# A change to a kernel

A Trainium2 kernel in Tile for eight cores. Each change is traced through the code before it is run; then its result is given, and at the end why.

## The inputs

From the reference program:

~~~python
kernel_name = 'mk_seq_preln_d1_jaxref_r8_5134b7'
~~~

The reference program's inputs, by name, type and shape, before any split over the cores:

~~~text
L0_attn_x: bfloat16 [4, 1024, 128]
L0_attn_time_decay: bfloat16 [128]
L0_attn_time_mix_k: bfloat16 [1, 1, 128]
L0_attn_time_mix_v: bfloat16 [1, 1, 128]
L0_attn_time_mix_r: bfloat16 [1, 1, 128]
L0_attn_Wk: bfloat16 [128, 128]
L0_attn_Wv: bfloat16 [128, 128]
L0_attn_Wr: bfloat16 [128, 128]
L0_attn_Wo: bfloat16 [128, 128]
L0_attn_ln_g: bfloat16 [128]
L0_attn_ln_b: bfloat16 [128]
L0_ffn_ew: bfloat16 [6, 3]
L0_ffn_act_w: bfloat16 [6]
L0_ffn_We: bfloat16 [20, 128, 128]
L0_ffn_be: bfloat16 [20, 128]
L0_ffn_Wq: bfloat16 [6, 128, 128]
L0_ffn_Wk: bfloat16 [6, 128, 128]
L0_ffn_Wv: bfloat16 [6, 128, 128]
L0_ffn_Wo: bfloat16 [6, 128, 128]
L0_ffn_ln_g: bfloat16 [128]
L0_ffn_ln_b: bfloat16 [128]
~~~

## The kernel

This version passes the check below.

~~~python
import concourse.bass as bass
import concourse.tile as tile
from concourse import mybir
from concourse.masks import make_identity
FP = mybir.dt.float32
BF = mybir.dt.bfloat16
ACT = mybir.ActivationFunctionType
ALU = mybir.AluOpType
AX = mybir.AxisListType
NN = 6
GROUPS = [list(range(8))]
def input_shard_spec():
    return {"L0_attn_x": (("core_a", "core_b"), None, None)}
def edges():
    out, lind = [], 0
    for c in range(NN):
        n = min(c + 1, 5)
        s = c - n
        out.append((lind + n - 1, lind, lind + n // 2, c - 1, s, s + n // 2))
        lind += n
    return out
def kernel(tc, ins, outs):
    nc = tc.nc
    out = outs[0]
    V, S, G, T = nc.vector, nc.scalar, nc.gpsimd, nc.tensor
    E = edges()
    pid = nc.partition_id()
    half = pid % 2
    peer = nc.s_assert_within(pid + 1 - half - half, 0, 7)
    from contextlib import ExitStack
    with ExitStack() as st:
        cp = st.enter_context(tc.tile_pool(name="const", bufs=1))
        fr = ExitStack()
        fp = fr.enter_context(tc.tile_pool(name="front", bufs=1))
        S.preload_act_table_set("natural_log_exp_and_others")
        idb = cp.tile([128, 128], BF, name="idb")
        make_identity(nc, idb[:])
        xt = cp.tile([128, 8, 128], BF, name="xt")
        xsrc = ins["L0_attn_x"][0].rearrange("(t p) f -> p t f", p=128)
        w4 = fp.tile([128, 4, 128], BF, name="w4")
        vec = fp.tile([32, 128], BF, name="vec")
        V.memset(vec[:], 0.0)
        for i in range(2):
            nc.scalar.dma_start(out=xt[:, 4 * i : 4 * i + 4, :], in_=xsrc[:, 4 * i : 4 * i + 4, :])
        for i, n in ((0, "Wk"), (2, "Wr")):
            nc.scalar.dma_start(out=w4[:, i, :], in_=ins["L0_attn_" + n][:, :])
        nc.sync.dma_start(out=vec[4:5, :], in_=ins["L0_attn_ln_g"][None, :])
        nc.sync.dma_start(out=vec[5:6, :], in_=ins["L0_attn_ln_b"][None, :])
        nc.sync.dma_start(out=vec[0:1, :], in_=ins["L0_attn_time_mix_k"][0])
        nc.sync.dma_start(out=vec[2:3, :], in_=ins["L0_attn_time_mix_r"][0])
        nc.gpsimd.dma_start(out=vec[1:2, :], in_=ins["L0_attn_time_mix_v"][0])
        nc.gpsimd.dma_start(out=w4[:, 1, :], in_=ins["L0_attn_Wv"][:, :])
        nc.gpsimd.dma_start(out=vec[3:4, :], in_=ins["L0_attn_time_decay"][None, :])
        nc.gpsimd.dma_start(out=vec[6:26, :], in_=ins["L0_ffn_be"][:, :])
        nc.gpsimd.dma_start(out=w4[:, 3, :], in_=ins["L0_attn_Wo"][:, :])
        ew_b = fp.tile([128, 18], BF, name="ew_b")
        nc.gpsimd.dma_start(out=ew_b[:], in_=ins["L0_ffn_ew"].rearrange("c k -> (c k)").partition_broadcast(128))
        aw_b = fp.tile([128, 6], BF, name="aw_b")
        nc.gpsimd.dma_start(out=aw_b[:], in_=ins["L0_ffn_act_w"][:].partition_broadcast(128))
        We = fp.tile([128, 20, 128], BF, name="We")
        Wq = fp.tile([128, NN, 128], BF, name="Wq")
        Wk = fp.tile([128, NN, 128], BF, name="Wk")
        Wv = fp.tile([128, NN, 128], BF, name="Wv")
        Wo = fp.tile([128, NN, 128], BF, name="Wo")
        WoR = fp.tile([128, NN, 2, 128], BF, name="WoR")
        G.memset(WoR[:], 0.0)
        wesrc = ins["L0_ffn_We"].rearrange("e i o -> i e o")
        nc.sync.dma_start(out=We[:, 0:3, :], in_=wesrc[:, 0:3, :])
        for t_, n in ((Wq, "Wq"), (Wk, "Wk"), (Wv, "Wv")):
            nc.sync.dma_start(out=t_[:], in_=ins["L0_ffn_" + n].rearrange("c i o -> i c o"))
        nc.sync.dma_start(out=We[:, 3:10, :], in_=wesrc[:, 3:10, :])
        nc.sync.dma_start(out=We[:, 10:20, :], in_=wesrc[:, 10:20, :])
        nc.sync.dma_start(out=Wo[:], in_=ins["L0_ffn_Wo"].rearrange("c i o -> i c o"))
        for j in range(4):
            for g in range(2):
                r0 = 64 * g + 16 * j
                nc.sync.dma_start(
                    out=WoR[32 * j : 32 * j + 16, :, g, :],
                    in_=ins["L0_ffn_Wo"][:, r0 : r0 + 16, :].rearrange("c d o -> d c o"),
                )
        gln = cp.tile([128, 128], BF, name="gln")
        nc.gpsimd.dma_start(out=gln[:], in_=ins["L0_ffn_ln_g"][:].partition_broadcast(128))
        bln = cp.tile([128, 128], BF, name="bln")
        nc.gpsimd.dma_start(out=bln[:], in_=ins["L0_ffn_ln_b"][:].partition_broadcast(128))
        kone = cp.tile([128, 1], FP, name="kone")
        V.memset(kone[:], 0.0)
        for j in range(4):
            V.memset(kone[32 * j : 32 * j + 1, :], 1.0)
        zT = fp.tile([128, 1025], BF, name="zT")
        V.memset(zT[:, 0:1], 0.0)
        ones1 = cp.tile([1, 128], BF, name="ones1")
        V.memset(ones1[:], 1.0)
        onesw = cp.tile([1, 512], BF, name="onesw")
        V.memset(onesw[:], 1.0)
        warmt = cp.tile([128, 512], BF, name="warmt")
        V.memset(warmt[:], 0.0)
        hT = cp.tile([128, 1024], BF, name="hT")
        x1 = cp.tile([128, 8, 128], FP, name="x1")
        x1o = cp.tile([128, 4, 128], FP, name="x1o")
        Cqk = cp.tile([128, NN, 2, 2, 128], BF, name="Cqk")
        Cv = cp.tile([128, NN, 128], BF, name="Cv")
        WoS = cp.tile([128, NN, 128], BF, name="WoS")
        WoP = cp.tile([128, NN, 2, 128], BF, name="WoP")
        WeS = cp.tile([128, NN, 128], BF, name="WeS")
        qbr = cp.tile([1, NN, 2, 128], BF, name="qbr")
        nb = cp.tile([128, NN], FP, name="nb")
        nbrow = cp.tile([1, 128], BF, name="nbrow")
        kaug = [[cp.tile([128, 1024], BF, name=f"ka{c}_{g}") for g in range(2)] for c in range(NN)]
        vaug = [cp.tile([128, 8, 8, 32], BF, name=f"va{c}") for c in range(NN)]
        sel = cp.tile([128, 4, 32], BF, name="sel")
        mw = [[cp.tile([128, 2, 4, 32], BF, name=f"mw{a}{g}") for g in range(2)] for a in range(2)]
        Wqa = cp.tile([128, NN, 2, 4, 32], BF, name="Wqa")
        Wka = cp.tile([128, NN, 2, 4, 32], BF, name="Wka")
        Wvs = cp.tile([128, NN, 128], BF, name="Wvs")
        WeT = cp.tile([128, 16, 128], BF, name="WeT")
        colsb = cp.tile([128, 32], BF, name="colsb")
        nbe = cp.tile([128, NN], FP, name="nbe")
        bv = cp.tile([128, NN], BF, name="bv")
        nb5 = cp.tile([128, 1], BF, name="nb5")
        used = sorted({e for r in E for e in r[:3]})
        slot_of = {e: i for i, e in enumerate(used)}
        def weT(e):
            return WeT[:, slot_of[e], :]
        with tc.tile_pool(name="fps", bufs=4, space=bass.MemoryType.PSUM) as pp, tc.tile_pool(
            name="fps1", bufs=2, space=bass.MemoryType.PSUM
        ) as pp1:
            mv1 = fp.tile([128, 8, 2], FP, name="mv1")
            rs1 = fp.tile([128, 8], FP, name="rs1")
            z = [[fp.tile([128, 128], BF, name=f"z{t}") for t in range(4 * i, 4 * i + 4)] for i in range(2)]
            ek = fp.tile([128, 1024], FP, name="ek")
            kv = fp.tile([128, 1024], FP, name="kv")
            er = fp.tile([128, 1024], FP, name="er")
            den = fp.tile([128, 1024], FP, name="den")
            num = fp.tile([128, 1024], FP, name="num")
            gg = fp.tile([128, 1024], BF, name="gg")
            h = [[fp.tile([128, 128], BF, name=f"h{t}") for t in range(4 * i, 4 * i + 4)] for i in range(2)]
            mv2 = fp.tile([128, 8, 2], FP, name="mv2")
            rs2 = fp.tile([128, 8], FP, name="rs2")
            nm1 = fp.tile([128, 8], FP, name="nm1")
            nm2 = fp.tile([128, 8], FP, name="nm2")
            eps1 = 1e-5
            cols = fp.tile([128, 32], FP, name="cols")
            tmc = fp.tile([128, 3], FP, name="tmc")
            td = fp.tile([128, 1], FP, name="td")
            wm = [[fp.tile([128, 128], BF, name=f"wm{i}{x}") for x in range(2)] for i in range(3)]
            wT = fp.tile([128, 4, 128], BF, name="wT")
            def warm(n):
                p_ = pp1.tile([128, 512], FP, name="wm_p", tag="t")
                for _ in range(n):
                    T.matmul(p_[:], warmt[:, 0:128], warmt[:], start=True, stop=True)
            def stats(src, mv, rstd, hf, k1, k0):
                stt = fp.tile([128, 4, 6], FP, name="bnst", bufs=4)
                lo = 4 * hf
                for i in range(4):
                    V.bn_stats(stt[:, i, :], src(i))
                for i in range(4):
                    V.bn_aggr(mv[:, lo + i, :], stt[:, i, :])
                V.tensor_scalar(rstd[:, lo : lo + 4], mv[:, lo : lo + 4, 1], k1, k0, op0=ALU.mult, op1=ALU.add)
                S.activation(rstd[:, lo : lo + 4], rstd[:, lo : lo + 4], ACT.Ln)
                S.activation(rstd[:, lo : lo + 4], rstd[:, lo : lo + 4], ACT.Exp, scale=-0.5)
            def normalise(dst, src, mv, rstd, nm, hf, on_act):
                lo = 4 * hf
                if on_act:
                    V.scalar_tensor_tensor(
                        nm[:, lo : lo + 4], mv[:, lo : lo + 4, 0], -1.0, rstd[:, lo : lo + 4], op0=ALU.mult, op1=ALU.mult
                    )
                for i in range(4):
                    t = lo + i
                    if i not in on_act:
                        V.tensor_scalar(
                            dst[hf][i][:], src(i), mv[:, t, 0:1], rstd[:, t : t + 1], op0=ALU.subtract, op1=ALU.mult
                        )
                    else:
                        S.activation(
                            dst[hf][i][:], src(i), ACT.Identity, bias=nm[:, t : t + 1], scale=rstd[:, t : t + 1]
                        )
            def xsl(hf):
                return lambda i: xt[:, 4 * hf + i, :]
            def zp_t(hf):
                zp = pp1.tile([128, 4, 128], BF, name="zp", tag="t")
                for i in range(4):
                    T.transpose(zp[:, i, :], z[hf][i][:], idb[:])
                return zp
            def zT_evac(hf, zp):
                S.activation(
                    zT[:, 1 + 512 * hf : 513 + 512 * hf],
                    zp[:].rearrange("p t f -> p (t f)"),
                    ACT.Identity,
                    bias=cols[:, 5:6],
                    scale=cols[:, 4:5],
                )
            ps = {}
            def kvr(hf):
                for i in (0, 2, 1):
                    p_ = ps[hf, i] = pp.tile([128, 512], FP, name="pkvr", tag="m")
                    T.matmul(p_[:], wm[i][0][:], zT[:, 1 + 512 * hf : 513 + 512 * hf], start=True, stop=False)
                    T.matmul(p_[:], wm[i][1][:], zT[:, 512 * hf : 512 + 512 * hf], start=False, stop=True)
            def half_of(hf):
                return slice(512 * hf, 512 * hf + 512)
            def exps(hf):
                sl = half_of(hf)
                S.activation(ek[:, sl], ps[hf, 0][:], ACT.Exp)
                S.activation(er[:, sl], ps[hf, 2][:], ACT.Exp, scale=-1.0)
            tdb = td[:, 0:1].to_broadcast([128, 512])
            def den_part(hf):
                sl = half_of(hf)
                init = 0.0 if hf == 0 else den[:, 511:512]
                V.tensor_tensor_scan(den[:, sl], tdb, ek[:, sl], init, op0=ALU.mult, op1=ALU.add)
                V.tensor_scalar(er[:, sl], er[:, sl], 1.0, 1e18, op0=ALU.add, op1=ALU.min)
                V.scalar_tensor_tensor(er[:, sl], den[:, sl], 1e-8, er[:, sl], op0=ALU.add, op1=ALU.mult)
                S.activation(er[:, sl], er[:, sl], ACT.Ln)
                S.activation(er[:, sl], er[:, sl], ACT.Exp, scale=-1.0)
            def num_part(hf):
                sl = half_of(hf)
                init = 0.0 if hf == 0 else num[:, 511:512]
                V.tensor_tensor(out=kv[:, sl], in0=ps[hf, 1][:], in1=ek[:, sl], op=ALU.mult)
                V.tensor_tensor_scan(num[:, sl], tdb, kv[:, sl], init, op0=ALU.mult, op1=ALU.add)
            yps = {}
            def wo_part(hf):
                sl = half_of(hf)
                V.tensor_tensor(out=gg[:, sl], in0=num[:, sl], in1=er[:, sl], op=ALU.mult)
                yp = yps[hf] = pp.tile([128, 4, 128], FP, name="yp", tag="m")
                for i in range(4):
                    t = 4 * hf + i
                    T.matmul(yp[:, i, :], idb[:], xt[:, t, :], start=True, stop=False)
                    T.matmul(yp[:, i, :], gg[:, 128 * t : 128 * t + 128], wT[:, 3, :], start=False, stop=True)
            def ysl(hf):
                return lambda i: yps[hf][:, i, :]
            def hT_part(hf):
                hp = pp1.tile([128, 4, 128], BF, name="hp", tag="t")
                for i in range(4):
                    T.transpose(hp[:, i, :], h[hf][i][:], idb[:])
                off = half * 512 if hf == 0 else 512 - half * 512
                V.tensor_copy(hT[:, bass.ds(off, 512)], hp[:].rearrange("p t f -> p (t f)"))
            ew = fp.tile([128, 6, 3], FP, name="ew")
            ewq = fp.tile([128, 6], FP, name="ewq")
            aw = fp.tile([128, 6], FP, name="aw")
            def prep_cols():
                cols_p = pp1.tile([128, 32], BF, name="cols_p", tag="t")
                T.transpose(cols_p[:], vec[:, :], idb[0:32, 0:32])
                V.tensor_copy(cols[:], cols_p[:])
                V.tensor_scalar(tmc[:], cols[:, 0:3], -1.0, 1.0, op0=ALU.mult, op1=ALU.add)
                S.activation(td[:], cols[:, 3:4], ACT.Exp)
            def prep_w():
                wT_p = pp1.tile([128, 4, 128], BF, name="wT_p", tag="t")
                for i in (0, 2, 1, 3):
                    T.transpose(wT_p[:, i, :], w4[:, i, :], idb[:])
                V.tensor_copy(wT[:], wT_p[:])
                for i in (0, 2, 1):
                    V.tensor_scalar(wm[i][0][:], wT[:, i, :], cols[:, i : i + 1], None, op0=ALU.mult)
                    V.tensor_scalar(wm[i][1][:], wT[:, i, :], tmc[:, i : i + 1], None, op0=ALU.mult)
            def scaled(c):
                for a_, w_, s_ in ((Wqa, Wq, ewq[:, c : c + 1]), (Wka, Wk, ew[:, c, 1:2])):
                    G.tensor_scalar(
                        a_[:, c].rearrange("p g j e -> p (g j) e")[:, :, 1:17],
                        w_[:, c].rearrange("p (gj d) -> p gj d", d=16),
                        s_,
                        1.0,
                        op0=ALU.mult,
                        op1=ALU.mult,
                    )
                G.tensor_scalar(Wvs[:, c, :], Wv[:, c, :], ew[:, c, 2:3], 1.0, op0=ALU.mult, op1=ALU.mult)
            def we_t(i0, n):
                wp = pp1.tile([128, 4, 128], BF, name="wp", tag="t")
                for i in range(n):
                    T.transpose(wp[:, i, :], We[:, used[i0 + i], :], idb[:])
                S.copy(WeT[:, i0 : i0 + n, :], wp[:, 0:n, :])
            def comp_qk_mm(p_, c):
                T.matmul(p_[:, 0:256], weT(E[c][0]), Wqa[:, c].rearrange("p g j e -> p (g j e)"), start=True, stop=True)
                T.matmul(p_[:, 256:512], weT(E[c][1]), Wka[:, c].rearrange("p g j e -> p (g j e)"), start=True, stop=True)
            def qb_mm(p_, c0):
                for i in range(2):
                    T.matmul(
                        p_[:, 256 * i : 256 * i + 256],
                        colsb[:, 6 + E[c0 + i][0] : 7 + E[c0 + i][0]],
                        Wqa[:, c0 + i].rearrange("p g j e -> p (g j e)"),
                        start=True,
                        stop=True,
                    )
            def cv_mm(p_, c0, n):
                for i in range(n):
                    T.matmul(
                        p_[:, 128 * i : 128 * i + 128], weT(E[c0 + i][2]), Wvs[:, c0 + i, :], start=True, stop=True
                    )
            def comp_qk(c):
                p_ = pp.tile([128, 512], FP, name="cq_p", tag="m")
                comp_qk_mm(p_, c)
                S.copy(Cqk[:, c].rearrange("p q g e -> p (q g e)"), p_[:])
            G.memset(Wqa[:], 0.0)
            G.memset(Wka[:], 0.0)
            ET = mybir.EngineType
            with tc.manual_schedule(engines={ET.PE, ET.Activation, ET.DVE}):
                warm(6)
                for hf in range(2):
                    stats(xsl(hf), mv1, rs1, hf, 1.0 + eps1, eps1 * eps1)
                prep_cols()
                normalise(z, xsl(0), mv1, rs1, nm1, 0, (1,))
                prep_w()
                zp0 = zp_t(0)
                zT_evac(0, zp0)
                normalise(z, xsl(1), mv1, rs1, nm1, 1, (1, 3))
                zp1 = zp_t(1)
                kvr(0)
                exps(0)
                zT_evac(1, zp1)
                V.tensor_copy(ew[:].rearrange("p c k -> p (c k)"), ew_b[:])
                V.tensor_scalar(ewq[:], ew[:, :, 0], 0.25, None, op0=ALU.mult)
                V.tensor_copy(aw[:], aw_b[:])
                V.tensor_copy(colsb[:], cols[:])
                den_part(0)
                num_part(0)
                kvr(1)
                exps(1)
                for c in range(NN):
                    scaled(c)
                wo_part(0)
                den_part(1)
                we_t(0, 3)
                we_t(3, 4)
                comp_qk(0)
                num_part(1)
                stats(ysl(0), mv2, rs2, 0, 1.0, 1e-5)
                wo_part(1)
                qb_p = pp.tile([1, 512], FP, name="qb_p", tag="m")
                qb_mm(qb_p, 0)
                S.copy(qbr[:, 0:2].rearrange("p c g e -> p (c g e)"), qb_p[:])
                normalise(h, ysl(0), mv2, rs2, nm2, 0, ())
                comp_qk(1)
                hT_part(0)
                stats(ysl(1), mv2, rs2, 1, 1.0, 1e-5)
                S.copy(x1[:, 0:4, :], yps[0][:])
                we_t(7, 4)
                comp_qk(2)
                we_t(11, 4)
                normalise(h, ysl(1), mv2, rs2, nm2, 1, ())
                warm(5)
                hT_part(1)
                S.copy(x1[:, 4:8, :], yps[1][:])
                cv_p = pp.tile([128, 512], FP, name="cv_p", tag="m")
                cv_mm(cv_p, 0, 4)
                S.copy(Cv[:, 0:4, :], cv_p[:].rearrange("p (c e) -> p c e", c=4))
            for j in range(4):
                G.tensor_copy(sel[:, j, :], idb[:, 32 * j + 16 : 32 * j + 17].to_broadcast([128, 32]))
            for a in range(2):
                for g in range(2):
                    G.memset(mw[a][g][:], 0.0)
            G.memset(vaug[0][:, :, :, 16:32].rearrange("p k h e -> p (k h) e"), 0.0)
            G.memset(vaug[0][:, :, :, 16:17].rearrange("p k h e -> p (k h) e"), 1.0)
            for c in range(NN):
                G.tensor_scalar(WoS[:, c, :], Wo[:, c, :], aw[:, c : c + 1], 1.0, op0=ALU.mult, op1=ALU.mult)
                G.tensor_scalar(
                    WoP[:, c].rearrange("p g o -> p (g o)"),
                    WoR[:, c].rearrange("p g o -> p (g o)"),
                    aw[:, c : c + 1],
                    1.0,
                    op0=ALU.mult,
                    op1=ALU.mult,
                )
                G.tensor_scalar(WeS[:, c, :], We[:, E[c][0], :], ew[:, c, 0:1], 1.0, op0=ALU.mult, op1=ALU.mult)
            for c in range(1, NN):
                G.memset(vaug[c][:, :, :, 16:32].rearrange("p k h e -> p (k h) e"), 0.0)
                G.memset(vaug[c][:, :, :, 16:17].rearrange("p k h e -> p (k h) e"), 1.0)
            G.tensor_copy(x1o[:], x1[:, bass.ds(half * 4, 4), :])
            for c in range(NN):
                G.tensor_scalar(
                    nbe[:, c : c + 1], cols[:, 6 + E[c][0] : 7 + E[c][0]], ew[:, c, 0:1], 1.0, op0=ALU.mult, op1=ALU.mult
                )
        fr.close()
        wk = st.enter_context(tc.tile_pool(name="work", bufs=2, reuse_waits="tile"))
        natp = st.enter_context(tc.tile_pool(name="natp", bufs=2, space=bass.MemoryType.PSUM, reuse_waits="tile"))
        stp = st.enter_context(tc.tile_pool(name="stp", bufs=3, space=bass.MemoryType.PSUM, reuse_waits="tile"))
        cxp = st.enter_context(tc.tile_pool(name="cxp", bufs=1, space=bass.MemoryType.PSUM, reuse_waits="tile"))
        own = {(-1, a): hT[:, 256 * a : 256 * a + 256] for a in range(2)}
        oth = {(-1, a): hT[:, 512 + 256 * a : 768 + 256 * a] for a in range(2)}
        for c in range(NN - 1):
            for a in range(2):
                own[c, a] = cp.tile([128, 256], BF, name=f"own{c}{a}")[:]
                if c < 3:
                    oth[c, a] = cp.tile([128, 256], BF, name=f"oth{c}{a}")[:]
        def src(n, q):
            return own[n, q] if q < 2 else oth[n, q - 2]
        cb = cxp.tile([128, 2, 256], FP, name="cb")
        qa, qm, pts, cns, rds, cts = {}, {}, {}, {}, {}, {}
        def make_k(c, g, b, with_box=False):
            n = E[c][4]
            box = []
            def pe():
                p_ = stp.tile([128, 512], FP, name="kp", tag="sp")
                box.append(p_)
                if n == -1:
                    T.matmul(p_[:], Cqk[:, c, 1, g, :], hT[:, 512 * b : 512 * b + 512], start=True, stop=True)
                else:
                    for i in range(2):
                        T.matmul(
                            p_[:, 256 * i : 256 * i + 256], Cqk[:, c, 1, g, :], src(n, 2 * b + i), start=True, stop=True
                        )
            return (pe, lambda: S.add(kaug[c][g][:, 512 * b : 512 * b + 512], box[0][:], kone[:, 0:1])) + (
                (box,) if with_box else ()
            )
        def make_v(c, qs):
            n = E[c][5]
            box = []
            def pe():
                p_ = stp.tile([128, len(qs), 2, 128], FP, name="vp", tag="sp")
                box.append(p_)
                for x, q in enumerate(qs):
                    for i in range(2):
                        T.matmul(
                            p_[:, x, i, :], src(n, q)[:, 128 * i : 128 * i + 128], Cv[:, c, :], start=True, stop=True
                        )
            def act():
                S.copy(
                    vaug[c][:, 2 * qs[0] : 2 * qs[0] + 2 * len(qs), :, 0:16],
                    box[0][:].rearrange("p x t (h d) -> p (x t) h d", d=16),
                )
            return pe, act
        def make_q(c, a, with_box=False):
            box = []
            def pe():
                qa[c, a] = wk.tile([128, 2, 256], BF, name="qa", bufs=4)
                p_ = stp.tile([128, 2, 256], FP, name="qp", tag="sp")
                box.append(p_)
                for g in range(2):
                    T.matmul(p_[:, g, :], qbr[:, c, g, :], onesw[:, 0:256], start=True, stop=False)
                    T.matmul(p_[:, g, :], Cqk[:, c, 0, g, :], own[c - 1, a], start=False, stop=True)
            return (pe, lambda: S.copy(qa[c, a][:], box[0][:])) + ((box,) if with_box else ())
        def late_qk(c):
            box = []
            def pe():
                p_ = stp.tile([128, 512], FP, name="lq", tag="sp")
                box.append(p_)
                comp_qk_mm(p_, c)
            return pe, lambda: S.copy(Cqk[:, c].rearrange("p q g e -> p (q g e)"), box[0][:])
        def late_v():
            box = []
            def pe():
                p_ = stp.tile([128, 256], FP, name="lv", tag="sp")
                box.append(p_)
                cv_mm(p_, 4, 2)
            return pe, lambda: S.copy(Cv[:, 4:6, :], box[0][:].rearrange("p (c e) -> p c e", c=2))
        def late_bv():
            box = []
            def pe():
                p_ = stp.tile([128, 8], FP, name="lbv", tag="sp")
                box.append(p_)
                for c in range(NN):
                    ev = E[c][2]
                    T.matmul(p_[:, c : c + 1], Wvs[:, c, :], colsb[:, 6 + ev : 7 + ev], start=True, stop=True)
            return pe, lambda: S.copy(bv[:], box[0][:, 0:NN])
        def late_nb():
            box = []
            def pe():
                p_ = stp.tile([128, 8], FP, name="lnb", tag="sp")
                box.append(p_)
                for c in range(NN):
                    T.matmul(p_[:, c : c + 1], WoS[:, c, :], bv[:, c : c + 1], start=True, stop=True)
            def act():
                V.tensor_tensor(out=nb[:], in0=box[0][:, 0:NN], in1=nbe[:], op=ALU.add)
                S.copy(nb5[:], nb[:, 5:6])
            return pe, act
        def late_row():
            box = []
            def pe():
                p_ = stp.tile([1, 128], FP, name="lrow", tag="sp")
                box.append(p_)
                T.matmul(p_[:], nb5[:], idb[:], start=True, stop=True)
            return pe, lambda: S.copy(nbrow[:], box[0][:])
        def late_qb(c0):
            box = []
            def pe():
                p_ = stp.tile([1, 512], FP, name="lb", tag="sp")
                box.append(p_)
                qb_mm(p_, c0)
            return pe, lambda: S.copy(qbr[:, c0 : c0 + 2].rearrange("p c g e -> p (c g e)"), box[0][:])
        def make_qm(c, a, g):
            box = []
            def pe():
                qm[c, a, g] = wk.tile([128, 256], BF, name="qm", bufs=3)
                p_ = stp.tile([128, 256], FP, name="q2", tag="sp")
                box.append(p_)
                T.matmul(p_[:], qbr[:, c, g, :], onesw[:, 0:256], start=True, stop=False)
                T.matmul(p_[:], Cqk[:, c, 0, g, :], own[c - 1, a], start=False, stop=False)
                for t in range(2):
                    T.matmul(
                        p_[:, 128 * t : 128 * t + 128],
                        mw[a][g][:, t].rearrange("p j e -> p (j e)"),
                        idb[:],
                        start=False,
                        stop=(t == 1),
                    )
            return pe, lambda: S.copy(qm[c, a, g][:], box[0][:])
        pmx = {}
        def nat_parts(c, a, g, u, pad):
            pr, t, kh = u // 4, (u // 2) % 2, u % 2
            if u == 0:
                pmx[c, a, g] = wk.tile([128, 2, 2, 4], FP, name="pm", bufs=3)
            pm = pmx[c, a, g]
            ns = natp.tile([128, 2, 512], FP, name="ns")
            def mm(i):
                left = pad if i == 0 else 0
                while left > 0:
                    n = min(512, left)
                    T.matmul(ns[0:32, 0, 0:n], idb[:, 0:32], hT[:, 0:n], start=True, stop=True)
                    left -= n
                rows = slice(64 * pr + 32 * i, 64 * pr + 32 * i + 32)
                T.matmul(
                    ns[:, i, :],
                    qa[c, a][rows, g, 128 * t : 128 * t + 128],
                    kaug[c][g][rows, 512 * kh : 512 * kh + 512],
                    start=True,
                    stop=True,
                )
            def red():
                V.tensor_reduce(pm[:, kh, t, 2 * pr : 2 * pr + 2], ns[:], axis=AX.X, op=ALU.max, negate=True)
                if u == 7:
                    V.tensor_tensor(out=mw[a][g][:, :, :, 0], in0=pm[:, 0], in1=pm[:, 1], op=ALU.min)
            return [lambda: mm(0), lambda: mm(1)], red
        EXP_ORDER = ((1, 0), (1, 1), (0, 0), (0, 1), (0, 2), (0, 3), (1, 2), (1, 3))
        def exp_parts(c, a, g, ue):
            pr, kc = EXP_ORDER[ue]
            mms, exps = [], []
            for i in range(2):
                hd = 4 * g + 2 * pr + i
                if kc == 0:
                    pts[c, a, hd] = wk.tile([128, 8, 256], BF, name="pt", bufs=12)
                pt = pts[c, a, hd]
                sp = stp.tile([128, 2, 256], FP, name="sp", tag="sp")
                rows = slice(64 * pr + 32 * i, 64 * pr + 32 * i + 32)
                k0 = 2 * kc
                for x in range(2):
                    def mm(sp=sp, x=x, rows=rows, kt=k0 + x):
                        T.matmul(
                            sp[:, x, :],
                            kaug[c][g][rows, 128 * kt : 128 * kt + 128],
                            qm[c, a, g][rows, :],
                            start=True,
                            stop=True,
                        )
                    mms.append(mm)
                exps.append(lambda sp=sp, pt=pt, k0=k0: S.activation(pt[:, k0 : k0 + 2, :], sp[:], ACT.Exp))
            return mms, exps
        begun = set()
        def ctx(c, a, g, pr, kc, last):
            for kt in (2 * kc, 2 * kc + 1):
                for i in range(2):
                    j = 2 * pr + i
                    hd = 4 * g + j
                    T.matmul(
                        cb[32 * j : 32 * j + 32, g, :],
                        vaug[c][:, kt, hd, :],
                        pts[c, a, hd][:, kt, :],
                        start=(c, a, hd) not in begun,
                        stop=last and kt % 2 == 1,
                    )
                    begun.add((c, a, hd))
        def post0(c, a, g):
            def act():
                cns[c, a, g] = wk.tile([128, 256], BF, name="cn", bufs=4)
                S.copy(cns[c, a, g][:], cb[:, g, :])
            return None, act
        def post1(c, a, g):
            box = []
            def pe():
                p_ = stp.tile([128, 256], FP, name="dn", tag="sp")
                box.append(p_)
                T.matmul(p_[:], sel[:].rearrange("p j e -> p (j e)"), cns[c, a, g][:], start=True, stop=True)
            def act():
                ld = wk.tile([128, 256], FP, name="ld")
                rd = rds[c, a, g] = wk.tile([128, 256], BF, name="rd")
                S.activation(ld[:], box[0][:], ACT.Ln)
                S.activation(rd[:], ld[:], ACT.Exp, scale=-1.0)
            return pe, act
        def post2(c, a, g):
            cts[c, a, g] = wk.tile([128, 256], BF, name="ct", bufs=4)
            V.tensor_tensor(out=cts[c, a, g][:], in0=cns[c, a, g][:], in1=rds[c, a, g][:], op=ALU.mult)
        def post3(c, a):
            box = []
            def pe():
                np_ = stp.tile([128, 256], FP, name="np_", tag="sp")
                box.append(np_)
                T.matmul(np_[:], WeS[:, c, :], own[c - 1, a], start=True, stop=False)
                for g in range(2):
                    T.matmul(np_[:], WoP[:, c, g, :], cts[c, a, g][:], start=False, stop=(g == 1))
            def act():
                S.add(own[c, a], box[0][:], nb[:, c : c + 1])
                if c < 3:
                    exchange(c, a)
            return pe, act
        def finish(c, a):
            ct = [cts[c, a, g] for g in range(2)]
            np_ = stp.tile([128, 2, 128], FP, name="nf", tag="sp")
            for t in range(2):
                T.matmul(np_[:, t, :], ones1[0:1, :], nbrow[0:1, :], start=True, stop=False)
                T.matmul(np_[:, t, :], own[c - 1, a][:, 128 * t : 128 * t + 128], WeS[:, c, :], start=False, stop=False)
                for g in range(2):
                    T.matmul(
                        np_[:, t, :], ct[g][:, 128 * t : 128 * t + 128], WoP[:, c, g, :], start=False, stop=(g == 1)
                    )
            stt = wk.tile([128, 2, 6], FP, name="fst")
            mv = wk.tile([128, 2, 2], FP, name="fmv")
            rs = wk.tile([128, 2], FP, name="frs")
            for t in range(2):
                V.bn_stats(stt[:, t, :], np_[:, t, :])
                V.bn_aggr(mv[:, t, :], stt[:, t, :])
            V.tensor_scalar(rs[:], mv[:, :, 1], 1e-6, None, op0=ALU.add)
            S.activation(rs[:], rs[:], ACT.Ln)
            S.activation(rs[:], rs[:], ACT.Exp, scale=-0.5)
            y = wk.tile([128, 2, 128], FP, name="fy")
            for t in range(2):
                V.tensor_scalar(
                    y[:, t, :], np_[:, t, :], mv[:, t, 0:1], rs[:, t : t + 1], op0=ALU.subtract, op1=ALU.mult
                )
            V.tensor_tensor(out=y[:], in0=y[:], in1=gln[:].unsqueeze(1).to_broadcast([128, 2, 128]), op=ALU.mult)
            V.tensor_tensor(out=y[:], in0=y[:], in1=bln[:].unsqueeze(1).to_broadcast([128, 2, 128]), op=ALU.add)
            fin = wk.tile([128, 2, 128], BF, name="fin")
            V.tensor_tensor(out=fin[:], in0=y[:], in1=x1o[:, 2 * a : 2 * a + 2, :], op=ALU.add)
            every = cp.tile([128, 8, 256], BF, name=f"ev{a}")
            with tc.collective(replica_groups=GROUPS, shared_outs=[every[:]], sems=1) as cc:
                (recv,) = cc.sems
                cc.remote_dma_broadcast_einops(
                    every[:], fin[:].rearrange("p t f -> p (t f)"), remote_sem=recv, repeat="R p f -> S p R f"
                )
                cc.wait_inc(recv, 16, acquire=[every[:]])
            dst = out.rearrange("b (h a t p) f -> a p (b h) t f", h=2, a=2, t=2)[a]
            for t in range(2):
                nc.sync.dma_start(out=dst[:, :, t], in_=every[:, :, 128 * t : 128 * t + 128])
        def exchange(c, a):
            rx = wk.tile([128, 8, 256], BF, name="rx", bufs=2)
            with tc.collective(replica_groups=GROUPS, shared_outs=[rx[:]], sems=1) as cc:
                (recv,) = cc.sems
                cc.remote_dma_broadcast_einops(rx[:], own[c, a], remote_sem=recv, repeat="R p f -> S p R f")
                cc.wait_inc(recv, 16, acquire=[rx[:]])
            G.tensor_copy(oth[c, a], rx[:, bass.ds(peer, 1), :].rearrange("p r f -> p (r f)"))
        phases = [(c, a, g) for c in range(NN) for a in range(2) for g in range(2)]
        NP = len(phases)
        LAG = 10
        steps = {}
        dves = {}
        cjobs = []
        def at(s, u, f, *args):
            steps.setdefault(8 * s + u, []).append((f, args))
        def kjobs(c):
            return [(make_k, c, g, b) for g in range(2) for b in range(2)]
        fill = [(make_k, 0, 1, 0), (make_k, 0, 1, 1), (make_v, 0, (0, 1)), (make_v, 0, (2, 3)), (make_q, 0, 1)]
        fill += kjobs(1) + [(late_qb, 2), (late_qk, 3), (late_qk, 4), (late_qk, 5), (late_v,), (late_qb, 4)] + kjobs(2)
        for i, f in enumerate(fill[:18]):
            at(0, (i + 1) // 2, *f)
        at(1, 4, *fill[18])
        for c, s0 in ((3, 5), (4, 9), (5, 13)):
            for i, f in enumerate(kjobs(c)):
                at(s0 + i // 2, (2, 6)[i % 2], *f)
        at(2, 5, late_bv)
        at(2, 7, late_nb)
        at(3, 1, late_row)
        vtick = {}
        for tk, c, qs in (
            (38, 1, (0,)),
            (44, 1, (2,)),
            (50, 1, (1,)),
            (56, 1, (3,)),
            (66, 2, (0, 1)),
            (68, 2, (2, 3)),
            (98, 3, (0, 1)),
            (100, 3, (2, 3)),
            (130, 4, (0, 1)),
            (132, 4, (2, 3)),
            (146, 5, (0, 1)),
            (148, 5, (2, 3)),
        ):
            at(0, tk, make_v, c, qs)
            for q in qs:
                vtick[c, q] = tk
        for p in range(NP):
            at(p + 1, 1, make_qm, *phases[p])
        ET = mybir.EngineType
        with tc.manual_schedule(engines={ET.PE, ET.Activation, ET.DVE}):
            first = [f(*args, True) for f, *args in [(make_k, 0, 0, 0), (make_k, 0, 0, 1), (make_q, 0, 0)]]
            for f in first:
                f[0]()
            V.tensor_scalar(kaug[0][0][:, 0:512], first[0][2][0][:], kone[:, 0:1], None, op0=ALU.add)
            first[1][1]()
            V.tensor_copy(qa[0, 0][:], first[2][2][0][:])
            for i in range(2):
                ns = natp.tile([128, 2, 512], FP, name="ns")
                T.matmul(ns[:, 0, :], warmt[:, 0:128], warmt[:], start=True, stop=True)
            tick = 0
            while True:
                s, u = divmod(tick, 8)
                e = tick - LAG
                if e >= 8 * NP and not cjobs and not any(k >= tick for k in list(steps) + list(dves)):
                    break
                mine = [f(*args) for f, args in steps.pop(tick, [])]
                live = 0 <= e < 8 * NP
                pad = max(0, 1100 - 512 * sum(1 for x in mine if x[0])) if tick < 16 else 256
                nm, red = nat_parts(*phases[s], u, pad) if s < NP else ([], None)
                em, ex = exp_parts(*phases[e // 8], e % 8) if live else ([], [])
                for o in (nm[0:1], em[0:1], nm[1:2], em[1:2]):
                    for f in o:
                        f()
                for f in em[2:4]:
                    f()
                for pe, act in mine:
                    if pe:
                        pe()
                n = 0
                while n < (8 if 57 <= tick < 60 else 2) and cjobs and cjobs[0][0] <= tick:
                    cjobs.pop(0)[1]()
                    n += 1
                for f in ex:
                    f()
                for pe, act in mine:
                    if act:
                        act()
                for f in dves.pop(tick, []):
                    f()
                if red:
                    red()
                if live:
                    c, a, g = phases[e // 8]
                    pr, kc = EXP_ORDER[e % 8]
                    rt = max(tick, vtick.get((c, 3 if (c, a, g) == (1, 0, 1) else kc), 0) - 1) + 2
                    last = kc == 3
                    cjobs.append((rt, lambda c=c, a=a, g=g, pr=pr, kc=kc, last=last: ctx(c, a, g, pr, kc, last)))
                    cjobs.sort(key=lambda x: x[0])
                    if e % 8 == 7:
                        t0 = rt
                        at(0, t0, post0, c, a, g)
                        at(0, t0 + 1, post1, c, a, g)
                        dves.setdefault(t0 + 2, []).append(lambda c=c, a=a, g=g: post2(c, a, g))
                        if g == 1:
                            if c < NN - 1:
                                at(0, t0 + 3, post3, c, a)
                                at(0, t0 + 4, make_q, c + 1, a)
                            else:
                                dves.setdefault(t0 + 2, []).append(lambda c=c, a=a: finish(c, a))
                tick += 1
~~~

## The check

Each version is built for the chip and then run in the instruction-level simulator with its race detector on. The run must end, and the outputs must be finite and agree with the reference within bounds. A version can fail by a data race, a semaphore race, a deadlock, NaN or inf, wrong values, a read of memory that it has not written, or a refusal by the build. The simulator fills memory that was never written with NaN and refuses most reads of bytes that still belong to an earlier tile. Tile gives a tile its slot at its first write; tiles of one tag take their slots in the order in which the code first writes them, while other ready work may be reordered; a deadlock over slots is found when the kernel is built. The race detector takes semaphore waits and drains, with what follows from them, as order. Queue order serves between TensorE's matmuls and transposes, except in the row-tile case below; on another engine it does not order a compute instruction's write after an earlier compute instruction's read, whatever the distance. It also counts as data races, when nothing orders them, two engines on one PSUM bank and 32-partition quadrant, reads included; two matmuls from different row tiles of one tiling mode into one bank and quadrant; and two Pool instructions in which different Q7 cores both read or both write the same 16 partitions, the cores being counted from each operand's start partition. A wait on an engine's compute instruction covers its earlier compute instructions. Most reads of SBUF or PSUM bytes last written under another tensor's name are refused, padding included.

## Change 1, to the kernel above

~~~diff
--- before.py
+++ after.py
@@ -82,10 +82,9 @@
         nc.gpsimd.dma_start(out=gln[:], in_=ins["L0_ffn_ln_g"][:].partition_broadcast(128))
         bln = cp.tile([128, 128], BF, name="bln")
         nc.gpsimd.dma_start(out=bln[:], in_=ins["L0_ffn_ln_b"][:].partition_broadcast(128))
-        kone = cp.tile([128, 1], FP, name="kone")
+        kone = cp.tile([1, 4, 32], BF, name="kone")
         V.memset(kone[:], 0.0)
-        for j in range(4):
-            V.memset(kone[32 * j : 32 * j + 1, :], 1.0)
+        V.memset(kone[:, :, 0:1], 1.0)
         zT = fp.tile([128, 1025], BF, name="zT")
         V.memset(zT[:, 0:1], 0.0)
         ones1 = cp.tile([1, 128], BF, name="ones1")
@@ -387,14 +386,19 @@
             def pe():
                 p_ = stp.tile([128, 512], FP, name="kp", tag="sp")
                 box.append(p_)
+                T.matmul(p_[:], kone[:].rearrange("p j e -> p (j e)"), onesw[:], start=True, stop=False)
                 if n == -1:
-                    T.matmul(p_[:], Cqk[:, c, 1, g, :], hT[:, 512 * b : 512 * b + 512], start=True, stop=True)
+                    T.matmul(p_[:], Cqk[:, c, 1, g, :], hT[:, 512 * b : 512 * b + 512], start=False, stop=True)
                 else:
                     for i in range(2):
                         T.matmul(
-                            p_[:, 256 * i : 256 * i + 256], Cqk[:, c, 1, g, :], src(n, 2 * b + i), start=True, stop=True
+                            p_[:, 256 * i : 256 * i + 256],
+                            Cqk[:, c, 1, g, :],
+                            src(n, 2 * b + i),
+                            start=False,
+                            stop=(i == 1),
                         )
-            return (pe, lambda: S.add(kaug[c][g][:, 512 * b : 512 * b + 512], box[0][:], kone[:, 0:1])) + (
+            return (pe, lambda: S.copy(kaug[c][g][:, 512 * b : 512 * b + 512], box[0][:])) + (
                 (box,) if with_box else ()
             )
         def make_v(c, qs):
@@ -572,7 +576,7 @@
             return pe, act
         def post2(c, a, g):
             cts[c, a, g] = wk.tile([128, 256], BF, name="ct", bufs=4)
-            V.tensor_tensor(out=cts[c, a, g][:], in0=cns[c, a, g][:], in1=rds[c, a, g][:], op=ALU.mult)
+            (G if c < NN - 1 else V).tensor_tensor(out=cts[c, a, g][:], in0=cns[c, a, g][:], in1=rds[c, a, g][:], op=ALU.mult)
         def post3(c, a):
             box = []
             def pe():
@@ -646,9 +650,9 @@
         for i, f in enumerate(fill[:18]):
             at(0, (i + 1) // 2, *f)
         at(1, 4, *fill[18])
-        for c, s0 in ((3, 5), (4, 9), (5, 13)):
+        for c, s0 in ((3, 6), (4, 10), (5, 14)):
             for i, f in enumerate(kjobs(c)):
-                at(s0 + i // 2, (2, 6)[i % 2], *f)
+                at(s0 + i, 7, *f)
         at(2, 5, late_bv)
         at(2, 7, late_nb)
         at(3, 1, late_row)
@@ -658,14 +662,14 @@
             (44, 1, (2,)),
             (50, 1, (1,)),
             (56, 1, (3,)),
-            (66, 2, (0, 1)),
-            (68, 2, (2, 3)),
-            (98, 3, (0, 1)),
-            (100, 3, (2, 3)),
-            (130, 4, (0, 1)),
-            (132, 4, (2, 3)),
-            (146, 5, (0, 1)),
-            (148, 5, (2, 3)),
+            (68, 2, (0, 1)),
+            (72, 2, (2, 3)),
+            (100, 3, (0, 1)),
+            (104, 3, (2, 3)),
+            (132, 4, (0, 1)),
+            (136, 4, (2, 3)),
+            (148, 5, (0, 1)),
+            (152, 5, (2, 3)),
         ):
             at(0, tk, make_v, c, qs)
             for q in qs:
@@ -677,7 +681,7 @@
             first = [f(*args, True) for f, *args in [(make_k, 0, 0, 0), (make_k, 0, 0, 1), (make_q, 0, 0)]]
             for f in first:
                 f[0]()
-            V.tensor_scalar(kaug[0][0][:, 0:512], first[0][2][0][:], kone[:, 0:1], None, op0=ALU.add)
+            V.tensor_copy(kaug[0][0][:, 0:512], first[0][2][0][:])
             first[1][1]()
             V.tensor_copy(qa[0, 0][:], first[2][2][0][:])
             for i in range(2):
@@ -718,7 +722,7 @@
                 if live:
                     c, a, g = phases[e // 8]
                     pr, kc = EXP_ORDER[e % 8]
-                    rt = max(tick, vtick.get((c, 3 if (c, a, g) == (1, 0, 1) else kc), 0) - 1) + 2
+                    rt = max(tick, vtick.get((c, 3 if (c, a, g) == (1, 0, 1) else kc), 0) - 1) + 2 - (e % 8 == 7)
                     last = kc == 3
                     cjobs.append((rt, lambda c=c, a=a, g=g, pr=pr, kc=kc, last=last: ctx(c, a, g, pr, kc, last)))
                     cjobs.sort(key=lambda x: x[0])
~~~

### Trace

1. Hunks in order.
   - `kone` becomes a `[1, 4, 32]` BF tile, zeroed, with 1.0 at e=0 of each j.
   - `make_k` gets a K=1 matmul of `kone` and `onesw` in an "sp" PSUM bank. The data matmuls become start=False, and the evacuation becomes `S.copy`.
   - `post2` moves to Pool for c < 5 (tags "ct", "cn", "rd").
   - K jobs for c=3, 4, 5 move to ticks 8*(s0+i)+7.
   - Most `make_v` ticks for c ≥ 2 change.
   - `kaug[0][0]` is evacuated by `V.tensor_copy`.
   - `rt` loses 1 when e % 8 == 7, which also moves t0.

2. Does the K=1 matmul reproduce the old ones rows? `kone` flattens to 128 columns with 1.0 at 0, 32, 64 and 96, the partitions of the old column vector. Both operands are BF, start at partition 0 and have K=1. The output is 512 fp32 columns, one bank. V writes all 128 elements of `kone`, and `onesw` is fully set. The e=0 columns of `Wka` stay zero because `scaled` fills 1:17, so those rows give 0+1.

3. Does accumulation hold? start=True covers all 512 columns of four quadrants and sets every written bit. The PSUM page of the Trainium skill says a later matmul without the first flag adds where the bit is set. For n != -1, both 256-column halves add onto written columns. The left half has stop=False, and the same page says the last flag has no observable effect. The two matmuls contract 1 and 128 rows, so they are not two row tiles of one tiling mode, and TensorE starts and completes them in program order. This closes.

4. Is `post2` on Pool legal? `cns`, `rds` and `cts` are all BF SBUF tiles on 128 partitions starting at 0, with no PSUM operand. ACT writes `cn` and `rd`, an ordinary tile dependence. The "rd" tag has two slots, so ACT may wait for Pool. Pool may be waiting in an `exchange`, but the sends of `own[c, a]` that this exchange needs read what earlier ACT work on all cores has already produced. No cycle appears. The "ct" tag has four slots, and each pair is released by `post3` one tick after the g=1 `post2`.

5. K jobs: c=3 runs at ticks 55, 63, 71, 79, and its score phases begin at 96. c=4 runs at 87 to 111, needed at 128. c=5 runs at 119, 127, 135, 143, needed at 160; it reads n=0, ready long before. These close.

6. V jobs for c ≥ 2: phase p, index k has its exponentials at tick 8p+k+10. c=2 starts at 74 against V ticks 68 and 72; c=3 at 106 against 100 and 104; c=4 at 138 against 132 and 136; c=5 at 170 against 148 and 152. c=5 reads node 2, whose `post3` for a=1 is at tick 109. These close.

7. Is the shortened `rt` safe in an ordinary phase? If k=7 runs at tick T, k=6 has rt=(T-1)+2=T+1 and k=7 has rt=T+1. The loop pops two jobs per tick, and the sort is stable, so both go out at T+1. `post0` has its act after the pops in that same tick, so `cb` is complete there. For phase 0, T=17: both jobs go at 18 and `post0` at 18. The last phase, p=23, has T=201 and both at 202. The ordinary case closes.

8. What of the phase where `vtick` binds? For (1, 0, 0), p=4, the ticks are 42 to 49 and V ticks are q0=38, q2=44, q1=50, q3=56. The rt values are:
   - k0 kc0: 44
   - k1 kc1: 49+2=51
   - k2 kc0: 46
   - k3 kc1: 51
   - k4 kc2: 48
   - k5 kc3: 55+2=57
   - k6 kc2: 50
   - k7 kc3: max(49, 55)+2-1=56

   The last job now comes before k5, and at the very tick of `make_v(1, (3,))`.

9. Emission within tick 56: `pe()` of `make_v` goes first, filling a PSUM tile. Then `cjobs.pop(0)[1]()` emits the k7 job. Then the act of `make_v` emits `S.copy(vaug[c][:, 2 * qs[0] ...`. By 56 the jobs at 44 to 51 are gone, so k7 is at the head and its `cjobs[0][0] <= tick` holds. Its `ctx` reads `vaug[1][:, 6, hd, :]` and `vaug[1][:, 7, hd, :]` for heads 2 and 3.

10. Who wrote those bytes? Columns 16:32 come from the two Pool memsets. Columns 0:16 of chunks 6 and 7 of `vaug[1]` are written only by the copy for q=3, emitted later in tick 56. No other line writes them. Tile derives dependences from trace order, so the copy is made to wait for the matmul's read. That orders the pair, so it is no race, but the matmul reads never-written SBUF, filled with NaN.

11. A second consequence: t0=56 places `post0(1, 0, 0)` in tick 56, while k5 (heads 0 and 1, kc3) is emitted at 57. `cns` would lack that contribution. It comes after the fault in step 10 in trace order. The next phase (1, 0, 1) gives k5 rt=57 and k7 rt=58, which is sound.

12. Weighing: the matmul read of unwritten V columns is fixed by trace order on every schedule and comes before the incomplete `cb` copy. The same read would carry NaN onward if it were not itself refused, so NaN is the alternative label. The forecast is a read of memory never written, in the k7 `ctx` of phase (1, 0, 0).

Verdict before the run: it reads memory that it has not written, or goes out of bounds (chance of passing: 3 in 100).

### Result

The version read memory that it had not written, or went out of bounds.

~~~text
concourse.bass_interp.WorkerFailure: Worker process crashed during simulation: 1 (exit code 1), 2 (exit code 1), 3 (exit code 1), 4 (exit code 1), 5 (exit code 1), 7 (exit code 1), 8 (exit code 1)
Worker 1 raised RuntimeError: Attempt to read data for sbuf tensor va1_218 (id: 49) accessed memory that's partially uninitialized
(The other workers' errors are in this exception's `raised`, and on stderr.)
~~~

## Trying a fix

Steps 8 to 10 found it: `va1_218`, reported by worker 1, is `vaug[1]`, read by the k7 job at tick 56. The repair must keep the one-tick saving off the `vtick` bound, which also cures step 11; moving the V job alone would leave the bound wrong.

~~~diff
--- before.py
+++ after.py
@@ -723,5 +723,5 @@
                     c, a, g = phases[e // 8]
                     pr, kc = EXP_ORDER[e % 8]
-                    rt = max(tick, vtick.get((c, 3 if (c, a, g) == (1, 0, 1) else kc), 0) - 1) + 2 - (e % 8 == 7)
+                    rt = max(tick - (e % 8 == 7), vtick.get((c, 3 if (c, a, g) == (1, 0, 1) else kc), 0) - 1) + 2
                     last = kc == 3
                     cjobs.append((rt, lambda c=c, a=a, g=g, pr=pr, kc=kc, last=last: ctx(c, a, g, pr, kc, last)))
~~~

Phase (1, 0, 0) now gives k7 max(48, 55) + 2 = 57, behind k5 and after the V copy. Tick 57 then holds two jobs of that phase and six of (1, 0, 1), exactly the eight pops allowed, and `post0` follows them. Phase (1, 0, 1) ends at 58; ordinary phases keep T+1. The remaining risk is a hidden fault in Pool `post2` or slot rotation; neither shows a cycle. Chance of passing: 88 in 100.

The patched version passed the check.

The run confirms that the patched version passes, but it was not run on a chip. The patch is a cure. The matmul is now traced after the V copy, so it waits for that copy. The repaired line changes `rt` for this unit alone, which gives up its one-tick gain: 57, as before the change, and its `post0` follows there. The other hunks passed together, and no run proves one alone.

## Why change 1 failed

The deciding rule comes from the code's emission order: Tile derives its dependences from that order, so it makes no read wait for a write that is traced later. Within a tick the loop emits the `make_v` matmuls, then the due `cjobs`, then the `make_v` act, so a job due in the V job's own tick reads too early. Before the change the full `+ 2` outside the `max` kept such a job one tick behind the copy. A chip would be harmed too: the matmul would take leftover SBUF bytes as V (not run).

The trace in hindsight. The forecast was right. Step 8 decided it by computing 56 for the last unit, and steps 9 and 10 placed the read before the only writer of columns 0:16. One detail of step 1 is loose: it says that most `make_v` ticks for c ≥ 2 change, but all eight do. Step 6 uses the new ticks correctly, so nothing rests on the slip.

The result settles the doubt in step 12 between NaN and a refused read: the read was refused. Step 11's second fault also stands in the failing code, where `cns` would miss the k5 contribution (not run). The patched version does not have it. There k5 and k7 both get 57, the stable sort keeps k5 first, the limit at that tick is 8 for exactly eight due jobs, and `post0` follows in tick 57.

To carry over. When a change brings a software-pipelined consumer forward, recompute its tick where the producer's floor binds, not only in ordinary phases. Compare the emission order of both inside that tick, and check that earlier partial sums still come before the copy-out.
